# A change to a kernel

A Trainium2 kernel in raw Bass. Each change is traced through the code before it is run; then its result is given, and at the end why.

## The inputs

From the reference program:

~~~python
kernel_name = 'mk_conv_preact_d2_conv_nchw64_8ecc4f'
_drawn_inputs = setup_inputs
def setup_inputs(seed: int = 0):
    np.random.seed(seed)
    _w = jnp.asarray
    def _rec_inputs():
        import jax
        import jax.numpy as jnp
        _gk = jax.random.key(seed)
        x = -0.000125 + 0.9999 * jax.random.normal(jax.random.fold_in(_gk, 1), (8, 64, 256, 256), jnp.float32)
        return x
    x = _rec_inputs()
    def _L0_conv_setup():
        import jax, jax.numpy as jnp
        import numpy as np
        from jax import lax
        KERNEL = 3
        STRIDE = 1
        PADDING = 1
        DILATION = 1
        key = jax.random.key(seed)
        k1, k2, k3, k4, k5 = jax.random.split(key, 5)
        B, C, H, W = (8, 64, 256, 256)
        x = jax.random.normal(k1, (B, C, H, W), dtype=jnp.float32)
        depthwise_weights = jax.random.normal(k2, (C, 1, KERNEL, KERNEL), dtype=jnp.float32)
        pointwise_weights = jax.random.normal(k3, (C, C, 1, 1), dtype=jnp.float32)
        attention_weights = jax.random.normal(k4, (C, C), dtype=jnp.float32)
        global_attention_weight = jax.random.normal(k5, (C, C), dtype=jnp.float32)
        return {'x': x, 'depthwise_weights': depthwise_weights, 'pointwise_weights': pointwise_weights, 'attention_weights': attention_weights, 'global_attention_weight': global_attention_weight}
    _L0_conv_all = _L0_conv_setup()
    _L0_conv_in = {k: v for k, v in _L0_conv_all.items() if k in ('depthwise_weights', 'pointwise_weights', 'attention_weights', 'global_attention_weight', )}
    del _L0_conv_all
    def _L1_conv_setup():
        import jax, jax.numpy as jnp
        import numpy as np
        from jax import lax
        B, CIN, COUT, K, H, W = (32, 64, 64, 3, 160, 160)
        STRIDE, PAD = (1, 1)
        key = jax.random.key(seed)
        kx, kw = jax.random.split(key)
        x = jax.random.normal(kx, (B, CIN, H, W), dtype=jnp.float32)
        fan_in, fan_out = (CIN * K * K, COUT * K * K)
        std = float(np.sqrt(2.0 / (fan_in + fan_out)))
        w = jax.random.normal(kw, (COUT, CIN, K, K), dtype=jnp.float32) * std
        return {'x': x, 'w': w}
    _L1_conv_all = _L1_conv_setup()
    _L1_conv_in = {k: v for k, v in _L1_conv_all.items() if k in ('w', )}
    del _L1_conv_all
    return {
        "x": x,
        "L0_conv_depthwise_weights": _L0_conv_in["depthwise_weights"],
        "L0_conv_pointwise_weights": _L0_conv_in["pointwise_weights"],
        "L0_conv_attention_weights": _L0_conv_in["attention_weights"],
        "L0_conv_global_attention_weight": _L0_conv_in["global_attention_weight"],
        "L1_conv_w": _L1_conv_in["w"],
    }
def setup_inputs(seed=0):
    import zlib
    import numpy as np
    out = dict(_drawn_inputs(seed))
    spreads = {}
    factors = {}
    for name, (base, spread) in spreads.items():
        noise = np.random.default_rng([zlib.crc32(name.encode()), seed]).standard_normal(out[name].shape)
        drawn = base * np.exp(spread * noise) if base else spread * noise
        out[name] = jnp.asarray(drawn.astype(out[name].dtype))
    for name, factor in factors.items():
        out[name] = (out[name] * factor).astype(out[name].dtype)
    return out
~~~

## The kernel

This version passes the check below. Parts that the changes do not touch are left out, as marked.

~~~python
from contextlib import ExitStack
import concourse.bass as bass
import numpy as np
from concourse import mybir
F32 = mybir.dt.float32
F16 = mybir.dt.float16
I16 = mybir.dt.int16
I32 = mybir.dt.int32
ALU = mybir.AluOpType
ACT = mybir.ActivationFunctionType
AX = mybir.AxisListType
RMAX = bass.bass_isa.ReduceOp.max
ds = bass.ds
C = 64
G = 4
RING = 41
LAG = 3
BEFORE = 34
SLOTS = 13
PLACES = 16
PIECES = 16
EPS = 1e-5
PACK = 1536.0
MAGIC = 12582912.0
XSCALE = 64.0
WEXP = 2.0 ** 13
PSCALE = 2.0 ** 12
class Chunk:
    def __init__(self, n):
        self.i = n % 32
        self.par = n % 2
        self.q = n % 4
        self.z = n % 3
    def at(self, number):
        return self.i == number
def conv_preact(nc, x, att, gatt, pwT, dw, w1T, w1n, ident, same_group, members, out):
    NB, _, H, W = x.shape
    NP = H // 2
    NC = NP // G
    NH = NC // 2
    HW = W // 2
    PW = W + 2
    HPW = HW + 2
    CE = G * W
    NPIECE = NC // PIECES if NC % PIECES == 0 else 1
    NPIECES = NC // NPIECE
    assert NC == 32
    xv = x.rearrange("b c (s r) w -> b r c s w", r=2)
    ov = out.rearrange("b c (s r) w -> b r c s w", r=2)
    def place(img, i):
        return (img * NC + i) % RING * CE
    def taken(img, ch):
        at = place(img, ch.i)
        first = 0 if ch.at(0) else 1
        if ch.at(NC - 1):
            return [(at + W, 1, G - 1)]
        after = place(img, ch.i + 1)
        if after == at + CE:
            return [(at + first * W, first, G + 1 - first)]
        return [(at + first * W, first, G - first), (after, G, 1)]
    def kept(ch):
        if ch.at(0):
            return [(G * ch.z, 0, 1), (G * ch.z + 1, 1, G)]
        return [(G * ch.z + 1, 1, G - 1 if ch.at(NC - 1) else G)]
    def again(ch):
        return [(0, G, 1)] if ch.z == 2 and not ch.at(NC - 1) else []
    def packed(ch):
        if ch.at(0):
            return [(0, 0, 1), (1, 1, G)]
        if ch.q < 3:
            return [(G * ch.q + 1, 1, G)]
        return [(G * ch.q + 1, 1, G - 1)] + ([] if ch.at(NC - 1) else [(0, G, 1)])
    def shared(ch):
        return G - 1 if ch.at(NC - 1) else G
    def together(ch):
        return [(0, 0, G + 1)] if ch.at(0) else kept(ch) + again(ch)
    def swaps(ch):
        return ([(G * ch.z, 0, 1)] if ch.at(0) else []) + [(G * ch.z + 1, 1, shared(ch))] + again(ch)
    def xh_count(n):
        return 32 * sum(len(swaps(Chunk(m))) for m in range(n % 2, n + 1, 2) if m > 0)
    def buf(ch, j):
        return 2 * G - 1 if j == 0 else G * ch.par + j - 1
    ALL = NB * NC
    def parts_at(t):
        return range(NC, NC + 3) if t == 0 else range(t + BEFORE, t + BEFORE + 1)
    AGGR_STEP, SCALE_STEP = NC - 3, NC - 2
    with ExitStack() as ctx:
        def sb(name, shape, dt):
            return ctx.enter_context(nc.sbuf_tensor(name, shape, dt))
        def sem(name):
            return ctx.enter_context(nc.semaphore(name))
        psA = ctx.enter_context(nc.psum_tensor("psA", [128, 2, CE], F32))
        psB = ctx.enter_context(nc.psum_tensor("psB", [128, 2, CE // 2], F32))
        psL = ctx.enter_context(nc.psum_tensor("psL", [128, 2, CE // 2], F32))
        psP = psL[:, 1, :]
        ring = sb("ring", [128, RING * CE], F32)
        xc = sb("xc", [128, G + 1, W], F32)
        xn = sb("xn", [128, 2 * G, PW], F16)
        xh = sb("xh", [128, SLOTS, PW], F16)
        xl = sb("xl", [128, SLOTS, PW], F16)
        sg = sb("sg", [128, G + 1, PW], F16)
# ... lines 102 to 108 left out
        W1 = sb("W1", [128, 3, 3, C], F16)
        bnt = sb("bnt", [128, 2 * NC, 6], F32)
        colp = sb("colp", [128, 2, NC], F32)
        smalls = sb("smalls", [128, 90], F32)
        sums = smalls[:, 0:12].rearrange("p (a k) -> p a k", a=2)
# ... lines 114 to 116 left out
        small = smalls[0:C, 58:66].rearrange("p (a k) -> p a k", a=2)
        wst, aggr = smalls[:, 40:48], smalls[:, 48:50]
        aggr4 = smalls[:, 50:58].rearrange("p (a k) -> p a k", a=2)
        st4 = smalls[:, 58:66].rearrange("p (a k) -> p a k", a=2)
        st, columns = smalls[:, 66:78], smalls[:, 78:89]
        MG = sb("MG", [128, 128], F32)
# ... lines 123 to 134 left out
        MT = nflat[:, 3 * C:4 * C]
        U2, soft = (nflat[0:C, k * C:(k + 2) * C].rearrange("p (a c) -> p a c", a=2) for k in (4, 6))
        GG = nflat[0:C, 8 * C:10 * C]
        w1t = pk[:].rearrange("p s w -> p (s w)")[:, 0:2 * 9 * C].bitcast(F32).rearrange("p (t c) -> p t c", t=9)
        w1s = xflat[:, 768:1056].bitcast(F16).rearrange("p (t c) -> p t c", t=9)
        magic, spare, early, mean0, rstd0, border, nmean_even, nmean_odd, osc, wmean, shift0 = (
            columns[:, k:k + 1] for k in range(11))
# ... lines 142 to 149 left out
        stats_chain = sem("stats_chain")
# ... lines 151 to 164 left out
        gg_rdy = sem("gg_ready")
        bn_done = sem("bn_done")
        xc_rdy = sem("xc_ready")
        xn_rdy = sem("xhigh_plain_ready")
        xh_rdy = sem("xhigh_ready")
        xh_in = [sem("xhigh_swapped_even"), sem("xhigh_swapped_odd")]
        right_rdy = sem("right_signs_scaled")
        xh_first = sem("xhigh_first_ready")
        xl_rdy = sem("xlow_ready")
        a_mm = sem("a_products")
        a_post = sem("a_added")
        straight_left = sem("straight_left_bank")
        cross_left = sem("crossing_left_bank")
        sign_left = sem("crossing_left_signs")
        products_done = sem("products_done")
        sums_done = sem("shared_products_done")
        sh_rdy = sem("row_sums_high_ready")
        pf_rdy = sem("shared_result_ready")
        norm_rdy = sem("normalisation_ready")
        lo_rdy = sem("low_weights_ready")
        border_rdy = sem("border_ready")
        prep_done = sem("preparation_done")
        avg_rdy = sem("avg_ready")
        mean1_rdy = sem("mean1_ready")
        sg_rdy = sem("signs_ready")
        pk_rdy = sem("packed_ready")
        b_mm = sem("b_products")
        rnd_rdy = sem("rounded_ready")
        suma_rdy = sem("suma_ready")
        y_rdy = sem("y_ready")
        aggr_rdy = sem("aggr_ready")
        gath_rdy = sem("stats_gathered")
        var_rdy = sem("var_ready")
        sqrt_rdy = sem("sqrt_ready")
        LO, HI = (0, C), (C, 128)
        def ld_count(g):
            return (g - NC) // 2 + 1
        block = ctx.enter_context(nc.Block())
        @block.sync
        def _(sp):
            def load_chunk(g):
                img, i = divmod(g, NC)
                if g >= NC + 2:
                    sp.wait_ge(ld[g % 2], 32 * (ld_count(g) - 1))
                if g >= RING:
                    sp.wait_ge(stored[(g - RING) % 2], 32 * ((g - RING) // 2 + 1))
                elif g == RING - 1:
                    sp.wait_ge(prep_done, 1)
                    sp.wait_ge(w_rdy, 3)
                at = place(img, i)
                for r in range(2):
                    sp.dma_start(ring[64 * r:64 * r + 64, at:at + CE],
                                 xv[img, r, :, i * G:i * G + G, :]).then_inc(ld[g % 2], 16)
            def swap_high(n):
                ch = Chunk(n)
                sp.wait_ge(xn_rdy, n + 1)
                if n >= 2:
                    sp.wait_ge(products_done, n - 1)
                for (i0, i1), (o0, o1) in ((LO, HI), (HI, LO)):
                    for slot, j, rows in swaps(ch):
                        k = buf(ch, j)
                        sp.dma_start(xh[o0:o1, slot:slot + rows, :],
                                     xn[i0:i1, k:k + rows, :]).then_inc(xh_in[n % 2], 16)
            def store_chunk(g):
                img, i = divmod(g, NC)
                sp.wait_ge(y_rdy, g + 1)
                if g >= 2:
                    sp.wait_ge(stored[g % 2], 32 * (g // 2))
                at = place(img, i)
                for r in range(2):
                    sp.dma_start(ov[img, r, :, i * G:i * G + G, :],
                                 ring[64 * r:64 * r + 64, at:at + CE]).then_inc(stored[g % 2], 16)
            for p in range(NPIECES):
                lo, hi = p * NPIECE, (p + 1) * NPIECE
                sp.dma_start(ring[0:64, lo * CE:hi * CE], xv[0, 0, :, lo * G:hi * G, :]).then_inc(piece_in[p], 16)
            sp.wait_ge(piece_in[NPIECES - 3], 32)
            for g in range(NC, RING):
                load_chunk(g)
            for t in range(ALL):
                if t + 1 < ALL:
                    swap_high(t + 1)
                if RING <= t + RING - LAG - 3 < ALL:
                    load_chunk(t + RING - LAG - 3)
                if t > LAG:
                    store_chunk(t - LAG - 1)
            for g in range(ALL - LAG - 1, ALL):
                store_chunk(g)
            for g in (ALL - 2, ALL - 1):
                sp.wait_ge(stored[g % 2], 32 * (g // 2 + 1))
        @block.gpsimd
        def _(pool):
            for k, src in enumerate((att, gatt)):
                nc.gpsimd.dma_start(attx[:, k, :], src).then_inc(att_in, 16)
            for dst, src in ((pwt, pwT), (idt, ident), (grp[:], same_group), (member, members), (dwt[0:C], dw),
                             (dwt[C:128], dw)):
                nc.gpsimd.dma_start(dst, src).then_inc(w_in, 16)
            for edge in (0, PW - 1):
                nc.gpsimd.memset(xh[:, :, edge:edge + 1], 0.0).then_inc(pz, 1)
                nc.gpsimd.memset(xl[:, :, edge:edge + 1], 0.0).then_inc(pz, 1)
            nc.gpsimd.memset(magic[:], MAGIC).then_inc(pz, 1)
# ... lines 265 to 277 left out
            for edge in (0, PW - 1):
                nc.gpsimd.memset(sg[:, :, edge:edge + 1], 0.0).then_inc(pz, 1)
                nc.gpsimd.memset(xn[:, :, edge:edge + 1], 0.0).then_inc(pz, 1)
            def low_part(n):
                ch = Chunk(n)
                pool.wait_ge(xn_rdy, n + 1)
                for slot, j, rows in kept(ch) + again(ch):
                    k = buf(ch, j)
                    ins = nc.gpsimd.tensor_tensor(xl[:, slot:slot + rows, 1:W + 1], xc[:, j:j + rows],
                                                  xn[:, k:k + rows, 1:W + 1], ALU.subtract)
                ins.then_inc(xl_rdy, 1)
            def pack(n):
                pool.wait_ge(right_rdy, n + 1)
                for slot, j, rows in packed(Chunk(n)):
                    here = pk[:, slot:slot + rows]
                    ins = nc.gpsimd.tensor_tensor(here, here, sg[:, j:j + rows, 0:HPW], ALU.add)
                ins.then_inc(pk_rdy, 1)
# ... lines 295 to 303 left out
        def _(act):
            def load_pieces(first, end):
                for p in range(first, end):
                    lo, hi = p * NPIECE, (p + 1) * NPIECE
                    nc.scalar.dma_start(ring[64:128, lo * CE:hi * CE],
                                        xv[0, 1, :, lo * G:hi * G, :]).then_inc(piece_in[p], 16)
            load_pieces(0, 6)
            for k in range(2):
                act.wait_ge(chain, 4)
                nc.scalar.activation(expd[:, k, :], attx[:, k, :], ACT.Exp, bias=small[:, k, 1:2],
                                     accum_out=small[:, k, 2:3]).then_inc(exps, 1)
            load_pieces(6, 10)
            act.wait_ge(w1_in, 16 * 4)
            nc.scalar.activation(w1s, w1t, ACT.Sign).then_inc(w1sign, 1)
            act.wait_ge(exps, 2)
            nc.scalar.activation(early[0:C, :], small[:, 1, 2:3], ACT.Sqrt)
            act.wait_ge(w1sign, 1)
            for (p0, p1), rows in ((LO, (1, 0, 2)), (HI, (2, 1, 0))):
                for k, dy in enumerate(rows):
                    ins = nc.scalar.activation(W1[p0:p1, :, k, :], w1s[p0:p1, 3 * dy:3 * dy + 3, :], ACT.Copy)
            ins.then_inc(w_rdy, 1)
            load_pieces(10, 12)
            act.wait_ge(mt_rdy, 1)
            for (p0, p1), rows in ((LO, (2, 1, 0)), (HI, (0, 1, 2))):
                for k, dy in enumerate(rows):
                    for dx in range(3):
                        ins = nc.scalar.activation(W0f[p0:p1, dx, k, :], MT[p0:p1, :], ACT.Copy,
                                                   scale=dwt[p0:p1, 3 * dy + dx:3 * dy + dx + 1])
                if p0 == 0:
                    load_pieces(12, 14)
            ins.then_inc(w0_blocks, 1)
            act.wait_ge(w0_blocks, 1)
            nc.scalar.activation(W0t, W0f, ACT.Abs).then_inc(abs_rdy, 1)
            load_pieces(14, NPIECES)
            act.wait_ge(scale_rdy, 1)
            nc.scalar.activation(W0t, W0f, ACT.Copy, scale=wst[:, 5:6]).then_inc(w0_rdy, 1)
            nc.scalar.activation(W0h[:], W0f, ACT.Copy, scale=wst[:, 5:6]).then_inc(w0_rdy, 1)
            for p0, p1 in (LO, HI):
                ins = nc.scalar.activation(idw[p0:p1, :], idt, ACT.Copy, scale=PSCALE)
            ins.then_inc(w_rdy, 1)
            act.wait_ge(pz, 15)
            def high_part(n):
                ch = Chunk(n)
                act.wait_ge(xc_rdy, n + 1)
                if n == 0:
                    nc.scalar.activation(xh[C:128, 0:G + 1, 1:W + 1], xc[0:C], ACT.Copy).then_inc(xh_rdy, 1)
                    return
                if n >= 2:
                    act.wait_ge(products_done, n - 1)
                    act.wait_ge(xl_rdy, n - 1)
                    act.wait_ge(sh_rdy, n - 1)
                if n > 1 and ch.at(1):
                    act.wait_ge(xh_in[0], xh_count(n - 1))
                for slot, j, rows in kept(ch):
                    k = buf(ch, j)
                    ins = nc.scalar.activation(xn[:, k:k + rows, 1:W + 1], xc[:, j:j + rows], ACT.Copy)
                ins.then_inc(xn_rdy, 1)
            def signs(n):
                img, i = divmod(n, NC)
                ch = Chunk(n)
                if ch.at(0):
                    act.wait_ge(mean1_rdy, img + 1)
                act.wait_ge(a_post, n + 1 if ch.at(NC - 1) else n + 2)
                if n > 0:
                    act.wait_ge(pk_rdy, n)
                pieces = taken(img, ch)
                if ch.at(0):
# ... lines 371 to 376 left out
                if n >= 3:
                    act.wait_ge(b_mm, n - 2)
                act.wait_ge(sg_rdy, n + 1)
                for slot, j, rows in packed(ch):
                    ins = nc.scalar.activation(pk[:, slot:slot + rows], sg[:, j:j + rows, HW:PW], ACT.Copy,
                                               scale=PACK)
                ins.then_inc(right_rdy, 1)
            def keep_shared(n):
                act.wait_ge(sums_done, n + 1)
                if n > 0:
                    act.wait_ge(a_mm, n)
                at = 2 * n % 4 * W
                nc.scalar.activation(pf[:, at:at + 2 * W], psP, ACT.Copy, scale=1.0 / PSCALE).then_inc(pf_rdy, 1)
            def round_b(n):
                act.wait_ge(b_mm, n + 1)
                if n >= 1:
                    act.wait_ge(y_rdy, n)
                nc.scalar.activation(rnd[:], psB[:, n % 2], ACT.Identity, bias=magic[:, 0:1],
                                     scale=1.0 / PACK).then_inc(rnd_rdy, 1)
            def square_root(img):
                act.wait_ge(var_rdy, img + 1)
                nc.scalar.activation(st[:, 6:7], st[:, 5:6], ACT.Sqrt).then_inc(sqrt_rdy, 1)
            square_root(0)
# ... lines 400 to 415 left out
        def _(pe):
# ... lines 417 to 427 left out
            def mean_average(img):
                pe.wait_ge(border_rdy, img + 1)
                if img > 0:
                    pe.wait_ge(y_rdy, img * NC - LAG)
                pe.matmul(psL[:, 0, 8:9], MG[:], border, start=True, stop=True).then_inc(avg_rdy, 1)
            def gather_stats(img):
                if img > 0:
                    pe.wait_ge(y_rdy, (img - 1) * NC + SCALE_STEP - LAG - 1)
                pe.wait_ge(aggr_rdy, img + 1)
                pe.matmul(psL[:, 0, 0:8], grp[:], aggr4.rearrange("p a k -> p (a k)"), start=True,
                          stop=True).then_inc(gath_rdy, 1)
            def columns(ch, first, pairs, width):
                slot = G * ch.z + first
                return [(slot if slot >= 0 else SLOTS - 2, pairs, 0, pairs * width)]
            def sign_columns(ch, first):
                slot = (G * ch.q + first) % PLACES
                cut = min(G, PLACES - slot)
                out = [(slot, cut, 0, cut * HW)]
                if cut < G:
                    out.append((0, G - cut, cut * HW, G * HW))
                return out
            def above_of(ch, g):
                if ch.at(0) and g == 0:
                    return [(G * ch.z, 1, W, 2 * W)]
                return columns(ch, 2 * g - 1, 2, W)
            def below_of(ch, g):
                below = columns(ch, 2 * g + 1, 2, W)
                if ch.at(NC - 1) and g == 1:
                    return [(below[0][0], 1, 0, W)]
                return below
            def piece(out0, src0, bank, weights, src, places, width, start, stop):
                for k, (slot, rows, c0, c1) in enumerate(places):
                    mm = pe.matmul(bank[out0:out0 + C, c0:c1], weights[src0:src0 + C, :],
                                   src[src0:src0 + C, slot:slot + rows, width[0]:width[0] + width[1]],
                                   start=start and k == 0, stop=stop and k + 1 == len(places))
                return mm
            def pair(cross, bank, src, dx, width, low, high, start, stop):
                piece(0, C if cross else 0, bank, low[0], src, low[1], (dx, width), start, stop)
                return piece(C, 0 if cross else C, bank, high[0], src, high[1], (dx, width), start, stop)
            def bank_of(ch, g):
                return psA[:, ch.par, 2 * W * g:2 * W * g + 2 * W]
            def own_high(ch, g, dx, cross, start):
                wt, at = W0h[:, dx, 1 if cross else 0, :], columns(ch, 2 * g, 2, W)
                return pair(cross, bank_of(ch, g), xh, dx, W, (wt, at), (wt, at), start, False)
            def beside_high(ch, g, dx):
                wt = W0h[:, dx, 2, :]
                return pair(False, bank_of(ch, g), xh, dx, W, (wt, above_of(ch, g)), (wt, below_of(ch, g)), False, False)
            def own_rest(ch, g, dx):
                wt, at = W0l[:, dx, 0, :], columns(ch, 2 * g, 2, W)
                return pair(False, bank_of(ch, g), xh, dx, W, (wt, at), (wt, at), False, False)
            def beside_rest(ch, g, dx):
                wt = W0l[:, dx, 2, :]
                return pair(False, bank_of(ch, g), xh, dx, W, (wt, above_of(ch, g)), (wt, below_of(ch, g)), False, False)
            def own_rest_natural(ch, dx):
                wt, k = W0l[:, dx, 3, :], buf(ch, 2)
                return pair(True, bank_of(ch, 1), xn, dx, W, (wt, [(k, 2, 0, 2 * W)]), (wt, [(k, 2, 0, 2 * W)]),
                            False, False)
            def centre_low(ch, g, dx):
                wt, at = W0h[:, dx, 1, :], columns(ch, 2 * g, 2, W)
                return pair(False, bank_of(ch, g), xl, dx, W, (wt, at), (wt, at), False, False)
            def own_low(ch, g, dx):
                wt, at = W0h[:, dx, 2, :], columns(ch, 2 * g, 2, W)
                return pair(True, bank_of(ch, g), xl, dx, W, (wt, at), (wt, at), False, False)
            def beside_low(ch, g, dx):
                wt = W0h[:, dx, 0, :]
                return pair(True, bank_of(ch, g), xl, dx, W, (wt, above_of(ch, g)), (wt, below_of(ch, g)), False, False)
            def first_row(ch, dx, cross):
                wt, at = W0l[:, dx, 1, :], columns(ch, 0, 1, W)
                return pair(cross, bank_of(ch, 0), xh, dx, W, (wt, at), (wt, at), False, False)
            def shared_rows(ch, dx):
                for half, rows in ((0, (0, 3)), (1, (1, 2))):
                    count = 1 if half == 0 and ch.at(NC - 1) else 2
                    at, step = rows[0], rows[1] - rows[0]
                    k0 = C * (1 - half)
                    mm = pe.matmul(psP[C * half:C * half + C, 0:count * W], W0l[k0:k0 + C, dx, 1, :],
                                   sh[k0:k0 + C, at:at + step * (count - 1) + 1:step, dx:dx + W],
                                   start=dx == 0, stop=dx == 2)
                return mm
# ... lines 506 to 523 left out
            def sign_own(ch, dx, cross, start, stop=False):
                at = sign_columns(ch, 0)
                return pair(cross, psB[:, ch.par], pk, dx, HW, (W1[:, dx, 0, :], at), (W1[:, dx, 1, :], at),
                            start, stop)
            def sign_beside(ch, dx):
                above = sign_columns(ch, -1)
                if ch.at(0):
                    above = [(0, G - 1, HW, G * HW)]
                below = sign_columns(ch, 1)
                if ch.at(NC - 1):
                    below = [(below[0][0], G - 1, 0, (G - 1) * HW)]
                return pair(True, psB[:, ch.par], pk, dx, HW, (W1[:, dx, 2, :], above), (W1[:, dx, 2, :], below),
                            False, False)
            def straight_signs(u, j):
                if j == 0:
                    pe.wait_ge(sign_left, u + 1)
                mm = sign_own(Chunk(u), j, False, False, j == 2)
                if j == 2:
                    mm.then_inc(b_mm, 1)
            def crossing_signs(u, j):
                ch = Chunk(u)
                if j == 0:
                    pe.wait_ge(pk_rdy, u + 1)
                    if u >= 2:
                        pe.wait_ge(suma_rdy, u - 1)
                if j < 3:
                    mm = sign_own(ch, j, True, j == 0)
                else:
                    mm = sign_beside(ch, j - 3)
                if j == 5:
                    mm.then_inc(sign_left, 1)
            def crossing(t, k):
# ... lines 556 to 565 left out
                elif k < 10:
                    if k == 7:
                        pe.wait_ge(xl_rdy, t + 1)
                    own_low(ch, 1, k - 7)
                elif k < 13:
# ... lines 571 to 634 left out
            for t in range(ALL):
# ... lines 636 to 639 left out
                else:
                    pe.wait_ge(xh_in[t % 2], xh_count(t))
                if t >= 2:
                    pe.wait_ge(a_post, t - 1)
                for k in range(31):
                    crossing(t, k)
                    straight(t, k)
                    if a == 1 and k == 4:
                        mean_average(img)
                    if a == SCALE_STEP and k == 4 and img + 1 < NB:
                        gather_stats(img + 1)
            pe.wait_ge(products_done, ALL)
            pe.wait_ge(pf_rdy, ALL)
            add_shared(ALL - 1, True)
            add_shared(ALL - 1, False).then_inc(a_mm, 1)
            for u in range(ALL - LAG, ALL):
                for j in range(6):
                    crossing_signs(u, j)
# ... lines 658 to 660 left out
        def _(dve):
            done = [0]
            def link(ins):
                done[0] += 1
                ins.then_inc(chain, 1)
                dve.wait_ge(chain, done[0])
            def bn_tuples(src, s):
                for g in range(CE // 512):
                    ins = nc.vector.bn_stats(bnt[:, ds(2 * s + g, 1), :].rearrange("p a s -> p (a s)"),
                                             src[:, 512 * g:512 * g + 512])
                return ins
            def edge_columns(at, rows):
                return ring[:, at:at + rows * W].rearrange("p (s w) -> p w s", s=rows)[:, 0:W:W - 1, :]
            def take_borders(img, i):
                at = place(img, i)
                ins = None
                if img > 0:
                    ins = nc.vector.reduce_sum(colp[:, :, i], edge_columns(at, G), AX.X)
                for edge, (p0, p1), lo in ((0, LO, at), (NC - 1, HI, at + CE - W)):
                    if i == edge:
                        nc.vector.reduce_sum(sums[p0:p1, img % 2, 1:2], ring[p0:p1, lo:lo + W], AX.X)
                        ins = nc.vector.tensor_copy(sums[p0:p1, img % 2, 4:6], ring[p0:p1, lo:lo + W:W - 1])
                return ins
            def stats_piece(p):
                lo, hi = p * NPIECE, (p + 1) * NPIECE
                dve.wait_ge(piece_in[p], 32)
                for i in range(lo, hi):
                    at = place(0, i)
                    ins = bn_tuples(ring[:, at:at + CE], i)
                    ins = take_borders(0, i) or ins
                return ins
            stats_piece(0)
            dve.wait_ge(att_in, 16 * 2)
            for k in range(2):
                link(nc.vector.reduce_max(small[:, k, 0:1], attx[:, k, :], AX.X))
                link(nc.vector.tensor_scalar(small[:, k, 1:2], small[:, k, 0:1], -1.0, None, ALU.mult))
            stats_piece(1)
            stats_piece(2)
            dve.wait_ge(exps, 2)
            for k in range(2):
                link(nc.vector.reciprocal(small[:, k, 3:4], small[:, k, 2:3]))
                ins = nc.vector.tensor_scalar(soft[:, k, :], expd[:, k, :], small[:, k, 3:4], None, ALU.mult)
            ins.then_inc(gt_rdy, 1)
            stats_piece(3)
# ... lines 705 to 722 left out
            for (p0, p1), y in ((LO, 2), (HI, 0)):
                nc.vector.reduce_sum(parts6[p0:p1, 0, 3:4], dwt[p0:p1, 3 * y:3 * y + 3], AX.X)
                for k, dx in ((4, 2), (5, 0)):
                    nc.vector.tensor_copy(coef[p0:p1, k:k + 1], dwt[p0:p1, 3 * y + dx:3 * y + dx + 1])
            link(nc.vector.reduce_sum(parts6[:, 0, 4:5], parts6[:, 0, 0:3], AX.X))
            nc.vector.tensor_scalar(coef[:, 0:1], parts6[:, 0, 4:5], float(H // 2 * W), None, ALU.mult)
            nc.vector.tensor_scalar(coef[:, 1:2], parts6[:, 0, 3:4], -1.0, None, ALU.mult)
            for k, dx in ((2, 2), (3, 0)):
                ins = nc.vector.tensor_scalar(coef[:, k:k + 1], parts6[:, 0, dx:dx + 1], -1.0, None, ALU.mult)
            ins.then_inc(prep_done, 1)
            stats_piece(7)
# ... lines 734 to 737 left out
            dve.wait_ge(abs_rdy, 1)
            nc.vector.reduce_max(wst[:, 0:1], w0tf, AX.X).then_inc(amax_rdy, 1)
            stats_piece(11)
            stats_piece(12)
            dve.wait_ge(amax_all, 1)
            link(nc.vector.tensor_scalar(wst[:, 2:3], wst[:, 1:2], 1e-30, None, ALU.max))
            link(nc.vector.tensor_scalar(wst[:, 3:4].bitcast(I32), wst[:, 2:3].bitcast(I32), 0x7F800000, None,
                                         ALU.bitwise_and))
            link(nc.vector.reciprocal(wst[:, 4:5], wst[:, 3:4]))
            nc.vector.tensor_scalar(wst[:, 5:6], wst[:, 4:5], WEXP, None, ALU.mult).then_inc(scale_rdy, 1)
            nc.vector.tensor_scalar(osc[:], wst[:, 3:4], 1.0 / (WEXP * XSCALE), None, ALU.mult)
            for p in range(13, NPIECES):
                ins = stats_piece(p)
            class Steps:
                def __init__(self, sem, each, img, k=0):
                    self.sem, self.count = sem, img * each + k
                def link(self, ins):
                    self.count = self.count + 1
                    ins.then_inc(self.sem, 1)
                    dve.wait_ge(self.sem, self.count)
            STATS_STEPS = 10
            def take_part(g):
                img, i = divmod(g, NC)
                dve.wait_ge(ld[g % 2], 32 * ld_count(g))
                at = place(img, i)
                bn_tuples(ring[:, at:at + CE], i)
                take_borders(img, i).then_inc(bn_done, 1)
            def stats_parts(img):
                steps = Steps(stats_chain, STATS_STEPS, img)
                if img > 0:
                    dve.wait_ge(bn_done, img * NC)
                nc.vector.memset(spare[:], 0.0)
                steps.link(nc.vector.bn_aggr(aggr, bnt[:].rearrange("p n s -> p (n s)")))
                nc.vector.tensor_scalar(aggr4[:, 0, :], member, aggr[:, 0:1], None, ALU.mult)
                nc.vector.tensor_scalar(aggr4[:, 1, :], member, aggr[:, 1:2], None,
                                        ALU.mult).then_inc(aggr_rdy, 1)
                nc.vector.tensor_copy(sums[:, img % 2, 0:1], aggr[:, 0:1])
                nc.vector.reduce_sum(sums[:, img % 2, 2:4], colp[:] if img > 0 else edge_columns(0, H // 2), AX.X)
            def stats_of_group(img):
                dve.wait_ge(gath_rdy, img + 1)
                steps = Steps(stats_chain, STATS_STEPS, img, 1)
                nc.vector.reduce_sum(st[:, 3:4], psL[:, 0, 4:8], AX.X)
                steps.link(nc.vector.reduce_sum(st[:, 2:3], psL[:, 0, 0:4], AX.X))
                steps.link(nc.vector.tensor_scalar(st4[:, 0, :], psL[:, 0, 0:4], 4.0, st[:, 2:3], ALU.mult,
                                                   ALU.subtract))
                steps.link(nc.vector.scalar_tensor_tensor(out=st4[:, 1, :], in0=st4[:, 0, :], scalar=0.25,
                                                          in1=st4[:, 0, :], op0=ALU.mult, op1=ALU.mult,
                                                          accum_out=st[:, 4:5]))
                nc.vector.tensor_scalar(st[:, 5:6], st[:, 4:5], st[:, 3:4], EPS, ALU.add,
                                        ALU.add).then_inc(var_rdy, 1)
            def scale_of_group(img):
                steps = Steps(stats_chain, STATS_STEPS, img, 4)
                dve.wait_ge(xc_rdy, img * NC)
                steps.link(nc.vector.tensor_copy(mean0[:], st[:, 2:3]))
                dve.wait_ge(sqrt_rdy, img + 1)
                steps.link(nc.vector.reciprocal(st[:, 7:8], st[:, 6:7]))
                steps.link(nc.vector.scalar_tensor_tensor(out=st[:, 9:10], in0=st[:, 5:6], scalar=st[:, 7:8],
                                                          in1=st[:, 7:8], op0=ALU.mult, op1=ALU.mult))
                steps.link(nc.vector.tensor_scalar(st[:, 10:11], st[:, 9:10], -0.5 * XSCALE, 1.5 * XSCALE, ALU.mult,
                                                   ALU.add))
                steps.link(nc.vector.tensor_tensor(rstd0[:], st[:, 10:11], st[:, 7:8], ALU.mult))
                nc.vector.scalar_tensor_tensor(out=shift0[:], in0=mean0[:], scalar=-1.0, in1=rstd0[:], op0=ALU.mult,
                                               op1=ALU.mult).then_inc(norm_rdy, 1)
                dve.wait_ge(norm_rdy, img + 1)
            def border_of_group(img):
                steps = Steps(stats_chain, STATS_STEPS, img, 9)
                steps.link(nc.vector.scalar_tensor_tensor(out=parts6[:, 0, :], in0=counts, scalar=mean0[:, 0:1],
                                                          in1=sums[:, img % 2, :], op0=ALU.mult, op1=ALU.subtract))
                nc.vector.scalar_tensor_tensor(out=parts6[:, 1, :], in0=parts6[:, 0, :], scalar=rstd0[:, 0:1],
                                               in1=coef, op0=ALU.mult, op1=ALU.mult,
                                               accum_out=border).then_inc(border_rdy, 1)
            def mean_of_x1(img):
                dve.wait_ge(avg_rdy, img + 1)
                nc.vector.tensor_scalar(nmean1[img % 2], psL[:, 0, 8:9], 4.0 / (2 * H * W * XSCALE), mean0[:, 0:1],
                                        ALU.mult, ALU.subtract).then_inc(mean1_rdy, 1)
                dve.wait_ge(mean1_rdy, img + 1)
            def normalise(img, ch):
                n = img * NC + ch.i
                for at, j, rows in taken(img, ch):
                    ins = nc.vector.tensor_scalar(xc[:, j:j + rows], ring[:, at:at + rows * W], mean0[:, 0:1],
                                                  rstd0[:, 0:1], ALU.subtract, ALU.mult)
                ins.then_inc(xc_rdy, 1)
            def sums_high(n):
                ch = Chunk(n)
                rows, lo = shared(ch), G * ch.z + 1
                if n > 0:
                    dve.wait_ge(xn_rdy, n + 1)
                    dve.wait_ge(xh_in[n % 2], xh_count(n))
                    dve.wait_ge(sums_done, n)
                k = buf(ch, 1)
                nc.vector.tensor_tensor(sh[:, 0:rows], xn[:, k:k + rows], xh[:, lo:lo + rows],
                                        ALU.add).then_inc(sh_rdy, 1)
            def add_layer0(img, ch):
                dve.wait_ge(a_mm, img * NC + ch.i + 1)
                at = place(img, ch.i)
                here = ring[:, at:at + CE]
                nc.vector.scalar_tensor_tensor(out=here, in0=psA[:, ch.par, :], scalar=osc[:, 0:1], in1=here,
                                               op0=ALU.mult, op1=ALU.add).then_inc(a_post, 1)
            def halves(img, ch):
                at = place(img, ch.i)
                here = ring[:, at:at + CE].rearrange("p (s w) -> p s w", s=G)
                return here, rnd[:].bitcast(I16)[:, :, 0:2 * HW:2], psL[:, 0, 0:G * HW].rearrange("p (s w) -> p s w", s=G)
            def add_left(img, ch):
                n = img * NC + ch.i
                here, right, left = halves(img, ch)
                if n > 0:
                    dve.wait_ge(y_rdy, n)
                dve.wait_ge(rnd_rdy, n + 1)
                nc.vector.scalar_tensor_tensor(out=left, in0=right, scalar=-PACK,
                                               in1=psB[:, ch.par, 0:G * HW].rearrange("p (s w) -> p s w", s=G),
                                               op0=ALU.mult, op1=ALU.add).then_inc(suma_rdy, 1)
                dve.wait_ge(suma_rdy, n + 1)
                nc.vector.scalar_tensor_tensor(out=here[:, :, 0:HW], in0=left, scalar=wmean[:, 0:1],
                                               in1=here[:, :, 0:HW], op0=ALU.mult, op1=ALU.add)
            def add_right(img, ch):
                here, right, left = halves(img, ch)
                nc.vector.scalar_tensor_tensor(out=here[:, :, HW:W], in0=right, scalar=wmean[:, 0:1],
                                               in1=here[:, :, HW:W], op0=ALU.mult,
                                               op1=ALU.add).then_inc(y_rdy, 1)
            def of(g):
                return g // NC, Chunk(g)
            link(ins)
            stats_parts(0)
            stats_of_group(0)
            scale_of_group(0)
            dve.wait_ge(w_rdy, 3)
            normalise(*of(0))
            dve.wait_ge(xc_rdy, 1)
            nc.vector.tensor_copy(xn[:, 2 * G - 1:2 * G, 1:W + 1], xc[:, 0:1])
            nc.vector.tensor_copy(xn[:, 0:G, 1:W + 1], xc[:, 1:G + 1]).then_inc(xn_rdy, 1)
            nc.vector.tensor_copy(xh[0:C, 0:G + 1, 1:W + 1], xc[C:128]).then_inc(xh_first, 1)
            border_of_group(0)
            dve.wait_ge(xh_first, 1)
            dve.wait_ge(xn_rdy, 1)
            dve.wait_ge(xh_rdy, 1)
            dve.wait_ge(xl_rdy, 1)
            normalise(*of(1))
            for t in range(ALL):
                img, a = divmod(t, NC)
                sums_high(t)
                if t > 0:
                    add_layer0(*of(t - 1))
                if a == SCALE_STEP and img + 1 < NB:
                    stats_of_group(img + 1)
                if a == 1:
                    mean_of_x1(img)
                if t > LAG:
                    add_left(*of(t - LAG - 1))
                for g in parts_at(t):
                    if g < ALL:
                        take_part(g)
                if t > LAG:
                    add_right(*of(t - LAG - 1))
                if img + 1 < NB:
                    if a == AGGR_STEP:
                        stats_parts(img + 1)
                    elif a == SCALE_STEP:
                        scale_of_group(img + 1)
                if t + 2 < ALL:
                    dve.wait_ge(xl_rdy, t + 2)
                    normalise(*of(t + 2))
                if a == SCALE_STEP and img + 1 < NB:
                    border_of_group(img + 1)
            add_layer0(*of(ALL - 1))
            for g in range(ALL - LAG - 1, ALL):
                add_left(*of(g))
                add_right(*of(g))
def kernel(x, L0_conv_depthwise_weights, L0_conv_pointwise_weights, L0_conv_attention_weights,
           L0_conv_global_attention_weight, L1_conv_w):
    import concourse.bacc as bacc
    from concourse.bass_utils import run_bass_kernel_spmd
    w1 = np.asarray(L1_conv_w)
    pair = (np.arange(128) % C) // 2
    arrays = {
        "x": x,
# ... lines 913 to 918 left out
        "ident": np.eye(C, dtype=np.float32),
        "same_group": 0.25 * (pair[:, None] == pair[None, :]).astype(np.float32),
        "members": np.eye(4, dtype=np.float32)[2 * (np.arange(128) // C) + np.arange(128) % 2],
    }
    arrays = {f"in_{k}": np.ascontiguousarray(v) for k, v in arrays.items()}
    nc = bacc.Bacc("TRN2", target_bir_lowering=False, num_devices=1)
    args = [nc.dram_tensor(k, v.shape, F32, kind="ExternalInput").ap() for k, v in arrays.items()]
    out = nc.dram_tensor("out_y", arrays["in_x"].shape, F32, kind="ExternalOutput").ap()
# ... lines 927 to 930 left out
~~~

## The check

Each version is built for the chip and then run in the instruction-level simulator with its race detector on. The run must end, and the outputs must be finite and agree with the reference within bounds. A version can fail by a data race, a semaphore race, a deadlock, NaN or inf, wrong values, a read of memory that it has not written, or a refusal by the build. The simulator fills memory that was never written with NaN and refuses most reads of bytes that still belong to an earlier tile.

## Change 1, to the kernel above

~~~diff
--- before.py
+++ after.py
@@ -74,16 +74,17 @@
         return G - 1 if ch.at(NC - 1) else G
     def together(ch):
         return [(0, 0, G + 1)] if ch.at(0) else kept(ch) + again(ch)
-    def swaps(ch):
-        return ([(G * ch.z, 0, 1)] if ch.at(0) else []) + [(G * ch.z + 1, 1, shared(ch))] + again(ch)
+    def singles(ch):
+        return ([(G * ch.z, 0, 1)] if ch.at(0) else []) + again(ch)
     def xh_count(n):
-        return 32 * sum(len(swaps(Chunk(m))) for m in range(n % 2, n + 1, 2) if m > 0)
+        return 32 * (n // 2 if n % 2 == 0 else n // 2 + 1)
     def buf(ch, j):
         return 2 * G - 1 if j == 0 else G * ch.par + j - 1
     ALL = NB * NC
     def parts_at(t):
         return range(NC, NC + 3) if t == 0 else range(t + BEFORE, t + BEFORE + 1)
-    AGGR_STEP, SCALE_STEP = NC - 3, NC - 2
+    JOIN_STEP, AGGR_STEP, SCALE_STEP = NC - 9, NC - 3, NC - 2
+    JOINED = JOIN_STEP + BEFORE - NC + 1
     with ExitStack() as ctx:
         def sb(name, shape, dt):
             return ctx.enter_context(nc.sbuf_tensor(name, shape, dt))
@@ -183,6 +184,7 @@
         norm_rdy = sem("normalisation_ready")
         lo_rdy = sem("low_weights_ready")
         border_rdy = sem("border_ready")
+        edge_rdy = sem("edge_row_ready")
         prep_done = sem("preparation_done")
         avg_rdy = sem("avg_ready")
         mean1_rdy = sem("mean1_ready")
@@ -220,11 +222,10 @@
                 sp.wait_ge(xn_rdy, n + 1)
                 if n >= 2:
                     sp.wait_ge(products_done, n - 1)
+                k, lo, rows = buf(ch, 1), G * ch.z + 1, shared(ch)
                 for (i0, i1), (o0, o1) in ((LO, HI), (HI, LO)):
-                    for slot, j, rows in swaps(ch):
-                        k = buf(ch, j)
-                        sp.dma_start(xh[o0:o1, slot:slot + rows, :],
-                                     xn[i0:i1, k:k + rows, :]).then_inc(xh_in[n % 2], 16)
+                    sp.dma_start(xh[o0:o1, lo:lo + rows, :],
+                                 xn[i0:i1, k:k + rows, :]).then_inc(xh_in[n % 2], 16)
             def store_chunk(g):
                 img, i = divmod(g, NC)
                 sp.wait_ge(y_rdy, g + 1)
@@ -243,11 +244,11 @@
             for t in range(ALL):
                 if t + 1 < ALL:
                     swap_high(t + 1)
+                if t > LAG + 1:
+                    store_chunk(t - LAG - 2)
                 if RING <= t + RING - LAG - 3 < ALL:
                     load_chunk(t + RING - LAG - 3)
-                if t > LAG:
-                    store_chunk(t - LAG - 1)
-            for g in range(ALL - LAG - 1, ALL):
+            for g in range(ALL - LAG - 2, ALL):
                 store_chunk(g)
             for g in (ALL - 2, ALL - 1):
                 sp.wait_ge(stored[g % 2], 32 * (g // 2 + 1))
@@ -352,8 +353,9 @@
                     act.wait_ge(products_done, n - 1)
                     act.wait_ge(xl_rdy, n - 1)
                     act.wait_ge(sh_rdy, n - 1)
-                if n > 1 and ch.at(1):
-                    act.wait_ge(xh_in[0], xh_count(n - 1))
+                for (i0, i1), (o0, o1) in ((LO, HI), (HI, LO)):
+                    for slot, j, rows in singles(ch):
+                        nc.scalar.activation(xh[o0:o1, slot:slot + rows, 1:W + 1], xc[i0:i1, j:j + rows], ACT.Copy)
                 for slot, j, rows in kept(ch):
                     k = buf(ch, j)
                     ins = nc.scalar.activation(xn[:, k:k + rows, 1:W + 1], xc[:, j:j + rows], ACT.Copy)
@@ -675,7 +677,10 @@
                 at = place(img, i)
                 ins = None
                 if img > 0:
-                    ins = nc.vector.reduce_sum(colp[:, :, i], edge_columns(at, G), AX.X)
+                    return nc.vector.reduce_sum(colp[:, :, i], edge_columns(at, G), AX.X)
+                return edge_row(img, i) or ins
+            def edge_row(img, i):
+                at, ins = place(img, i), None
                 for edge, (p0, p1), lo in ((0, LO, at), (NC - 1, HI, at + CE - W)):
                     if i == edge:
                         nc.vector.reduce_sum(sums[p0:p1, img % 2, 1:2], ring[p0:p1, lo:lo + W], AX.X)
@@ -755,19 +760,29 @@
                     self.count = self.count + 1
                     ins.then_inc(self.sem, 1)
                     dve.wait_ge(self.sem, self.count)
-            STATS_STEPS = 10
+            STATS_STEPS = 12
             def take_part(g):
                 img, i = divmod(g, NC)
                 dve.wait_ge(ld[g % 2], 32 * ld_count(g))
                 at = place(img, i)
                 bn_tuples(ring[:, at:at + CE], i)
                 take_borders(img, i).then_inc(bn_done, 1)
+            flat = bnt[:].rearrange("p n s -> p (n s)")
+            cut = 12 * JOINED
+            first_tuples, joined, last_tuples = flat[:, 0:cut], flat[:, cut - 3:cut], flat[:, cut - 3:12 * NC]
+            def join_tuples(img):
+                steps = Steps(stats_chain, STATS_STEPS, img)
+                dve.wait_ge(bn_done, (img - 1) * NC + JOINED)
+                steps.link(nc.vector.bn_aggr(aggr, first_tuples))
+                nc.vector.memset(joined[:, 0:1], float(JOINED * CE))
+                nc.vector.tensor_copy(joined[:, 1:2], aggr[:, 0:1])
+                steps.link(nc.vector.tensor_scalar(joined[:, 2:3], aggr[:, 1:2], float(JOINED * CE), None, ALU.mult))
             def stats_parts(img):
-                steps = Steps(stats_chain, STATS_STEPS, img)
+                steps = Steps(stats_chain, STATS_STEPS, img, 2)
                 if img > 0:
                     dve.wait_ge(bn_done, img * NC)
                 nc.vector.memset(spare[:], 0.0)
-                steps.link(nc.vector.bn_aggr(aggr, bnt[:].rearrange("p n s -> p (n s)")))
+                steps.link(nc.vector.bn_aggr(aggr, last_tuples if img > 0 else flat))
                 nc.vector.tensor_scalar(aggr4[:, 0, :], member, aggr[:, 0:1], None, ALU.mult)
                 nc.vector.tensor_scalar(aggr4[:, 1, :], member, aggr[:, 1:2], None,
                                         ALU.mult).then_inc(aggr_rdy, 1)
@@ -775,7 +790,7 @@
                 nc.vector.reduce_sum(sums[:, img % 2, 2:4], colp[:] if img > 0 else edge_columns(0, H // 2), AX.X)
             def stats_of_group(img):
                 dve.wait_ge(gath_rdy, img + 1)
-                steps = Steps(stats_chain, STATS_STEPS, img, 1)
+                steps = Steps(stats_chain, STATS_STEPS, img, 3)
                 nc.vector.reduce_sum(st[:, 3:4], psL[:, 0, 4:8], AX.X)
                 steps.link(nc.vector.reduce_sum(st[:, 2:3], psL[:, 0, 0:4], AX.X))
                 steps.link(nc.vector.tensor_scalar(st4[:, 0, :], psL[:, 0, 0:4], 4.0, st[:, 2:3], ALU.mult,
@@ -786,7 +801,7 @@
                 nc.vector.tensor_scalar(st[:, 5:6], st[:, 4:5], st[:, 3:4], EPS, ALU.add,
                                         ALU.add).then_inc(var_rdy, 1)
             def scale_of_group(img):
-                steps = Steps(stats_chain, STATS_STEPS, img, 4)
+                steps = Steps(stats_chain, STATS_STEPS, img, 6)
                 dve.wait_ge(xc_rdy, img * NC)
                 steps.link(nc.vector.tensor_copy(mean0[:], st[:, 2:3]))
                 dve.wait_ge(sqrt_rdy, img + 1)
@@ -800,7 +815,7 @@
                                                op1=ALU.mult).then_inc(norm_rdy, 1)
                 dve.wait_ge(norm_rdy, img + 1)
             def border_of_group(img):
-                steps = Steps(stats_chain, STATS_STEPS, img, 9)
+                steps = Steps(stats_chain, STATS_STEPS, img, 11)
                 steps.link(nc.vector.scalar_tensor_tensor(out=parts6[:, 0, :], in0=counts, scalar=mean0[:, 0:1],
                                                           in1=sums[:, img % 2, :], op0=ALU.mult, op1=ALU.subtract))
                 nc.vector.scalar_tensor_tensor(out=parts6[:, 1, :], in0=parts6[:, 0, :], scalar=rstd0[:, 0:1],
@@ -857,6 +872,9 @@
             def of(g):
                 return g // NC, Chunk(g)
             link(ins)
+            spare_steps = Steps(stats_chain, STATS_STEPS, 0)
+            spare_steps.link(nc.vector.memset(spare[:], 0.0))
+            spare_steps.link(nc.vector.memset(spare[:], 0.0))
             stats_parts(0)
             stats_of_group(0)
             scale_of_group(0)
@@ -877,27 +895,34 @@
                 sums_high(t)
                 if t > 0:
                     add_layer0(*of(t - 1))
-                if a == SCALE_STEP and img + 1 < NB:
+                scaling = a == SCALE_STEP and img + 1 < NB
+                if scaling:
                     stats_of_group(img + 1)
                 if a == 1:
                     mean_of_x1(img)
                 if t > LAG:
                     add_left(*of(t - LAG - 1))
+                if scaling:
+                    scale_of_group(img + 1)
+                if t + 2 < ALL:
+                    dve.wait_ge(xl_rdy, t + 2)
+                    normalise(*of(t + 2))
                 for g in parts_at(t):
                     if g < ALL:
                         take_part(g)
                 if t > LAG:
                     add_right(*of(t - LAG - 1))
                 if img + 1 < NB:
-                    if a == AGGR_STEP:
+                    if a == 10:
+                        edge_row(img + 1, 0)
+                    elif a == JOIN_STEP:
+                        join_tuples(img + 1)
+                    elif a == AGGR_STEP:
                         stats_parts(img + 1)
-                    elif a == SCALE_STEP:
-                        scale_of_group(img + 1)
-                if t + 2 < ALL:
-                    dve.wait_ge(xl_rdy, t + 2)
-                    normalise(*of(t + 2))
-                if a == SCALE_STEP and img + 1 < NB:
-                    border_of_group(img + 1)
+                    elif a == NC - 1:
+                        edge_row(img + 1, NC - 1).then_inc(edge_rdy, 1)
+                        dve.wait_ge(edge_rdy, img + 1)
+                        border_of_group(img + 1)
             add_layer0(*of(ALL - 1))
             for g in range(ALL - LAG - 1, ALL):
                 add_left(*of(g))
~~~

### Trace

1. The hunks in order.
- `swaps` becomes `singles` (j=0 row of an image's first chunk, plus `again`); `xh_count` becomes a closed form; `JOIN_STEP`, `JOINED` and `edge_rdy` are added.
- `swap_high` issues two DMAs per chunk instead of two per piece. Stores move one step later and ahead of the load.
- `high_part` loses the `xh_in[0]` wait and gains ACT copies xc to xh.
- `take_borders` is split from `edge_row`; `join_tuples` rewrites part of `bnt`; the `stats_chain` offsets change.
- In the DVE loop, `scale_of_group` and `normalise` move before `take_part` and `add_right`. `border_of_group` moves to a=31.

2. Does `xh_count` match the increments? Each n>0 gives two DMAs, 32 in all. Even n=2 gives 32 and n=4 gives 64. Odd n=1 gives 32 and n=3 gives 64. The last, n=255, gives 32*128. All match. Chunks n and n+2 share a semaphore, but swap n+2 waits `products_done` n+1, which follows PE's wait on chunk n's full count, so increments cannot mix.

3. Who tells PE that the ACT-written rows are there? The `singles` copies precede the `kept` copies, whose last instruction increments `xn_rdy`. ACT is strict FIFO according to the Trainium skill's ScalarE and TensorE queue description. The swap DMA waits `xn_rdy` n+1 and PE waits `xh_in` for that DMA. The chain holds.

4. Do the ACT writes hit live xh slots? Slot 0 is written when z=2. Chunk n-1 (z=1) uses slots 3..8, and chunk n-2 (z=0), which uses slot 0, is closed by `act.wait_ge(products_done, n - 1)`. For n at an image start, slot 4z lies just past chunk n-1's three shared rows. `below_of` for NC-1, g=1 reads one row, slot 4z'+3, so slot 4z is not read. Its older content came from chunk n-4 and was last used by n-3. DMA n-1 writes only 4z'+1..4z'+3. DVE's `sums_high` reads of n-4 are covered by `sh_rdy` n-1. Later DMA n+2 rewrites slot 4z only after `products_done` n+1.

5. Edges: ACT writes columns 1..256. Columns 0 and 257 keep the Pool memset zeros over all slots, with ACT behind `pz` 15. The operand crosses partition halves as the n=0 copy already does, fp32 in and fp16 out, the same rounding as xn.

6. The removed wait guarded xn buffer 7, which holds j=0 of an image's first chunk and is overwritten by the next chunk (4*1+4-1=7). Its DMA reader is gone: `swap_high` starts at `buf(ch,1)`=0 for three further rows. Its other reader is `low_part(n-1)`. `high_part(n)` waits `xc_rdy` n+1, and `normalise(n)` waited `xl_rdy` n, so `low_part(n-1)` is finished. PE's `own_rest_natural` uses buffers 1 and 2 for that chunk. Nothing is left exposed.

7. Reuse of xc: `normalise(t+2)` still waits `xl_rdy` t+2. `low_part(t+1)` follows `xn_rdy` t+2, hence every ACT read of xc, singles included.

8. Stores: first at t=5, chunk 0. At t=6, `load_chunk(41)` waits `stored[0]` 32, issued at t=5. In general load t+35 needs the store of t-6, issued at step t-1. The tail begins at ALL-5 while the loop ends with ALL-6, so every chunk is stored once. `take_part(t+34)` at DVE step t needs a load from SP step t-1, behind a store that needs `add_right(t-6)` of DVE step t-2. No cycle.

9. Join: at a=23 the last part taken is 23+34-32=25, so 26 chunks are in. `bn_done` has reached (img-1)*32+26, matching the wait. `cut`=312; `joined` is floats 309..311, a finished triple. The later chunk 26 starts at 312. The new triple is count 26624, mean, variance*count. `last_tuples` has 384-309=75 values, 25 triples. Is an odd number of triples, or unequal counts, acceptable to `bn_aggr`? The Trainium skill does not say. The three-value layout suggests that weighting by the stored count is its purpose, and no printed line objects.

10. Same-engine hazards: aggr is linked before its two readers. The joined memset and copy precede the linked `tensor_scalar` on the same FIFO, and more waits follow before a=29. Part i=0 of the following image rewrites `bnt` at a=30, after `stats_parts` at a=29.

11. Chain counts per image: join 1,2; parts 3; group 4..6; scale 7..11; border 12. The stride is 12. Image 0 spends two spare memsets first, so `stats_parts(0)` waits 3 correctly.

12. Border: `edge_row(img+1,0)` at a=10 reads a chunk taken at a=30 of the image before (t=0 for image 1), still raw since `add_layer0` reaches it at its own a=1. `edge_row(img+1,31)` at a=31 reads a chunk taken at a=29. Both write `sums[(img+1)%2]`, last read by the border of img-1. Edge 31 returns an instruction, so `.then_inc` is valid; `edge_rdy` goes 1..7 with waits 1..7. `border_rdy` now comes at DVE t=31, and PE needs it at a=1, k=4. DVE t=31 requires `xl_rdy` 33, reached from `high_part(32)`, which of PE's counts needs only `products_done` 31. No cycle.

13. mean0 and rstd0: `scale_of_group(img+1)` at a=30 precedes the first `normalise` of that image and follows `normalise` of chunk 31 (a=29), satisfying `xc_rdy` (img+1)*32. The `add_right` left behind uses `wmean`, not mean0. `mean_of_x1` at a=1 sees its own image's value. `gather_stats` writes psL after `y_rdy` t-4, and `stats_of_group` reads it before `add_left` reuses the bank. That order is kept.

14. Can the earlier waits close a cycle? DVE now waits `sqrt_rdy` and `xl_rdy` t+2 before `add_right(t-4)`. A cycle needs ACT to place `round_b(t-3)`, which waits `y_rdy` t-3, ahead of `high_part(t+1)` or `square_root`. The ACT step order is left out. `round_b(t-3)` also needs `b_mm` t-2, whose crossing half runs in PE step t, while of PE's counts `high_part(t+1)` needs only that of chunk t-1's products. The printed lines force no such placement. `round_b(t-4)` is safe there, since it needs only `add_right(t-5)` and `b_mm` t-3, which PE raises in step t-1.

15. Weighing: every printed read and write has an order. The riskiest new access is the ACT write of xh slot 0 or 4z, closed by `act.wait_ge(products_done, n - 1)` and the `xn_rdy` chain. What remains open is the hidden ACT order around `square_root` and the 25-triple `bn_aggr`. The forecast is a pass.

Verdict before the run: it passes the check (chance of passing: 80 in 100).

### Result

The version passed the check. It also gave the right result on a Trainium2 chip.

## Why change 1 passed

A near version failed with a data race:

~~~text
RaceCondition: Single-core race (core 0)
READ(colp) without proper synchronization with prior op WRITE(colp) which is DVE instruction #431, but this READ is only synchronized with DVE instructions through #426.
Prior Instruction I-45233 : DVE TensorReduce out=[dt.float32@colp_set+1:[[64, 128], [32, 2]]] in=[dt.float32@ring_set+24576:[[41984, 128], [255, 2], [256, 4]]] op=AluOpType.add axis=AxisListType.X  update:S[bn_done]++1
Current Instruction I-45236 : DVE TensorReduce out=[dt.float32@smalls_set+8:[[90, 128], [1, 2]]] in=[dt.float32@colp_set:[[64, 128], [32, 2], [1, 32]]] op=AluOpType.add axis=AxisListType.X 
~~~

From that version to this one:

~~~diff
--- before.py
+++ after.py
@@ -185,4 +185,5 @@
         lo_rdy = sem("low_weights_ready")
         border_rdy = sem("border_ready")
+        edge_rdy = sem("edge_row_ready")
         prep_done = sem("preparation_done")
         avg_rdy = sem("avg_ready")
@@ -786,9 +787,6 @@
                 nc.vector.tensor_scalar(aggr4[:, 1, :], member, aggr[:, 1:2], None,
                                         ALU.mult).then_inc(aggr_rdy, 1)
-            def edge_sums(img):
                 nc.vector.tensor_copy(sums[:, img % 2, 0:1], aggr[:, 0:1])
                 nc.vector.reduce_sum(sums[:, img % 2, 2:4], colp[:] if img > 0 else edge_columns(0, H // 2), AX.X)
-                if img > 0:
-                    edge_row(img, NC - 1)
             def stats_of_group(img):
                 dve.wait_ge(gath_rdy, img + 1)
@@ -879,5 +877,4 @@
             spare_steps.link(nc.vector.memset(spare[:], 0.0))
             stats_parts(0)
-            edge_sums(0)
             stats_of_group(0)
             scale_of_group(0)
@@ -924,5 +921,6 @@
                         stats_parts(img + 1)
                     elif a == NC - 1:
-                        edge_sums(img + 1)
+                        edge_row(img + 1, NC - 1).then_inc(edge_rdy, 1)
+                        dve.wait_ge(edge_rdy, img + 1)
                         border_of_group(img + 1)
             add_layer0(*of(ALL - 1))
~~~

The easiest place to break was the colp sum. Column i of `colp` is rewritten by `take_part` of the same i one image later.

Here `reduce_sum(sums[:, img % 2, 2:4], colp[:] ...)` stays in `stats_parts`, run at a=29. For image 1 that is t=29: chunk 63 has just been taken, and `dve.wait_ge(bn_done, img * NC)` demands 32, every part of the image. Image 2's first part, chunk 64, comes at t=30.

The near version moved the sum into `edge_sums`, at a=31. The message's write is column 1 from `ring_set+24576`, place 24, which fits chunk 65 (65 mod 41 = 24), taken at t=31 with no later `bn_done` wait. The message has the read synchronized only through DVE #426, while the write is #431. By then chunk 64 has also replaced column 0, so the sum would mix images even with a wait (wrong values not run).

The rule, that queue order on the Vector engine does not make a same-engine read-after-write safe, comes from the Trainium skill's Vector engine page and the message.

What is left at a=31 is `edge_row`. Its writes to `sums` are closed by `edge_rdy` before `border_of_group` reads them; the near version had no such wait directly after `edge_row`, a likely second pair, not named.

The trace in hindsight. The forecast was right. Steps 10 to 12 carried most of it: `bnt` reuse at a=30 against `stats_parts` at a=29, the chain counts, and the `edge_rdy` wait. The same argument for `colp`, the buffer the near version raced on, was never made.

Step 4 is false at n=96, where z=0. "slot 4z lies just past chunk n-1's three shared rows": chunk 95 has z=2 and rows 9..11, so slot 12 lies past them, not slot 0. "Later DMA n+2 rewrites slot 4z": `swap_high(98)` writes 9..12, and slot 0 is rewritten by ACT in `high_part(98)`.

Step 9's doubt about 25 triples is settled by the correct result on simulator and chip. Step 14 rested on left-out ACT order; the pass shows no deadlock.

To carry over. When a reduction over a buffer with one column per part is moved to a later pipeline step, check which parts of the next image have already rewritten its columns, and whether a completion wait covers the last write before the read, even on one Vector queue.
